# A change to a kernel

A Trainium2 kernel in raw Bass. Each change is traced through the code before it is run; then its result is given, and at the end why.

## The inputs

From the reference program:

~~~python
kernel_name = 'mk_dlrm_tower_d1_rec_r8_6693c5'
~~~

The reference program's inputs, by name, type and shape:

~~~text
r_dense_t: float32 [512, 256]
ids: int32 [512, 26]
tbl_0: float32 [12500, 64]
tbl_1: float32 [1000, 64]
tbl_2: float32 [12500, 64]
tbl_3: float32 [1000, 64]
tbl_4: float32 [1000, 64]
tbl_5: float32 [1000, 64]
tbl_6: float32 [12500, 64]
tbl_7: float32 [125000, 64]
tbl_8: float32 [1250, 64]
tbl_9: float32 [125000, 64]
tbl_10: float32 [125000, 64]
tbl_11: float32 [1250, 64]
tbl_12: float32 [12500, 64]
tbl_13: float32 [1250, 64]
tbl_14: float32 [12500, 64]
tbl_15: float32 [1000, 64]
tbl_16: float32 [1250, 64]
tbl_17: float32 [1250, 64]
tbl_18: float32 [1250, 64]
tbl_19: float32 [12500, 64]
tbl_20: float32 [1250, 64]
tbl_21: float32 [1250, 64]
tbl_22: float32 [1250, 64]
tbl_23: float32 [12500, 64]
tbl_24: float32 [12500, 64]
tbl_25: float32 [1250, 64]
W_top1: float32 [768, 512]
b_top1: float32 [512]
W_top2: float32 [512, 256]
b_top2: float32 [256]
W_top3: float32 [256, 1]
L0_rec_Wd: float32 [128, 256]
L0_rec_gd: float32 [128]
L0_rec_bd: float32 [128]
L0_rec_Ws: float32 [128, 64]
L0_rec_gs: float32 [128]
L0_rec_bs: float32 [128]
L0_rec_Wsi: float32 [32, 26]
L0_rec_gsi: float32 [32]
L0_rec_bsi: float32 [32]
L0_rec_Wl: float32 [512, 528]
L0_rec_gl: float32 [512]
L0_rec_bl: float32 [512]
~~~

## The kernel

This version passes the check below.

~~~python
from contextlib import ExitStack
import numpy as np
import concourse.bass as bass
from concourse import mybir
F32 = mybir.dt.float32
BF16 = mybir.dt.bfloat16
I32 = mybir.dt.int32
U32 = mybir.dt.uint32
ALU = mybir.AluOpType
ACT = mybir.ActivationFunctionType
AX = mybir.AxisListType
P = 128
BATCH, NT, D = 512, 26, 64
DENSE, E, PROJ = 256, 128, 32
MAXD, KEEP = 512, 384
F1, F2 = 512, 256
EPS = 1e-5
GROUPS = BATCH // P
HALF = P // 2
CHUNKS = HALF * NT // P
UNITS = 4
UB = HALF // UNITS
UNIT_CHUNKS = [range(0, 4), range(4, 7), range(7, 10), range(10, 13)]
COLS = PROJ + 2
SQ = PROJ // 8
SLOTS = PROJ // 4 + 1
LAST = SLOTS - 1
PAIR_SLOTS = [*range(SQ), LAST]
WS = len(PAIR_SLOTS)
SUMS = PROJ + COLS
NPAIR = (PROJ + 1) * PROJ // 2
PCH = 5
ZK, DK = KEEP // P, DENSE // P
MT1, MT2 = F1 // P, F2 // P
OT = MAXD // P
def a_pieces():
    out, off = [], 0
    for k in range(UNITS):
        unit = []
        for c in range(CHUNKS):
            lo = max(UB * k, (P * c) // NT)
            hi = min(UB * k + UB - 1, (P * c + P - 1) // NT)
            if lo <= hi:
                unit.append((c, lo, hi, off))
                off += hi - lo + 1
        out.append(unit)
    return out, off
PIECES, AB = a_pieces()
COL = {}
NCOL = 0
for _name, _n in (("wsT", E), ("ident", P), ("blk", P), ("eps", 1), ("gsr", E), ("gd", 1), ("bd", 1), ("gl", ZK),
                  ("bl", ZK), ("b1", MT1), ("b2", MT2), ("w3", MT2), ("grow", WS), ("gcol", WS), ("gI", PCH),
                  ("gJ", PCH), ("hI", PCH), ("hJ", PCH), ("one_row", 1), ("moved", SQ), ("own", AB),
                  ("wrow", CHUNKS * PROJ)):
    COL[_name] = (NCOL, NCOL + _n)
    NCOL += _n
PARTS = 3
BCOL = {}
NBCOL = 0
for _name, _n in (("bs", E), ("pick_bs", PARTS), ("pick_ws", PARTS), ("wsi", PROJ * NT)):
    BCOL[_name] = (NBCOL, NBCOL + _n)
    NBCOL += _n
def program(nc, t, out):
    ctx = ExitStack()
    with ctx:
        def sb(name, shape, dt=F32):
            return ctx.enter_context(nc.sbuf_tensor(name, shape, dt))
        def bank(name, shape):
            return ctx.enter_context(nc.psum_tensor(name, shape, F32))
        def sem(name):
            return ctx.enter_context(nc.semaphore(name))
        ids = sb("ids", [P, (GROUPS + 2) * 2 * CHUNKS], I32)
        cols = sb("cols", [P, NCOL])
        bcols = sb("bcols", [PARTS * PARTS, NBCOL])
        wdT = sb("wdT", [P, DK, E])
        denT = sb("denT", [P, DK, BATCH])
        w1d = sb("w1d", [P, DK, F1])
        w1z = sb("w1z", [P, ZK, F1])
        wf = sb("wf", [P, WS, MAXD])
        wlT = sb("wlT", [P, PCH, MAXD])
        ce = sb("ce", [P, 3, PCH, SUMS])
        w2 = sb("w2", [P, MT1, F2])
        loads = dict(ids=ids, cols=cols, late_cols=cols, bcols=bcols, wdT=wdT, denT=denT, w1d=w1d, w1z=w1z, wf=wf, wlT=wlT, ce=ce, w2=w2)
        early = COL["gsr"][0]
        first_loads = [("ids", [slice(None)]), ("cols", [slice(0, early)]), ("wdT", [slice(None)]), ("denT", [0, 1]),
                       ("late_cols", [slice(early, NCOL)]), ("w1d", [0, 1]), ("bcols", [slice(None)])]
        later_loads = [("ce", range(3)), ("wlT", range(PCH)), ("wf", range(WS)), ("w1z", range(ZK)),
                       ("w2", [slice(0, 2), slice(2, 4)])]
        count = {name: 16 * len(parts) for name, parts in first_loads + later_loads}
        def of(name):
            return cols[:, COL[name][0]:COL[name][1]]
        def col(name, i=0, p0=0, p1=P):
            return cols[p0:p1, COL[name][0] + i:COL[name][0] + i + 1]
        def bof(name):
            return bcols[:, BCOL[name][0]:BCOL[name][1]]
        ident = of("ident")
        base = ids[:, (GROUPS + 1) * 2 * CHUNKS:(GROUPS + 2) * 2 * CHUNKS]
        idx = sb("idx", [P, 2, 2 * CHUNKS], I32)
        mean = sb("mean", [P, 8])
        wsc = sb("wsc", [P, E])
        wse = sb("wse", [P, 2 * D])
        form = sb("form", [P, P])
        ypad = sb("ypad", [P, 2, E])
        nmean = sb("nmean", [P, CHUNKS])
        wcen = sb("wcen", [P, CHUNKS, PROJ])
        wbd = sb("wbd", [P, AB, PROJ])
        wdc = sb("wdc", [P, DK, E])
        jcol = sb("jcol", [P, PROJ])
        R9 = PARTS * PARTS
        whole = sb("whole", [R9, E + PROJ])
        split = sb("split", [R9, PARTS, E + PROJ], BF16)
        rest = sb("rest", [R9, 2, E + PROJ])
        bmean = sb("bmean", [R9, 2])
        bias_l = sb("bias_l", [P, E], BF16)
        picked = sb("picked", [R9, PROJ], BF16)
        bias_r = sb("bias_r", [P, UB, PROJ], BF16)
        xsq = sb("xsq", [P, GROUPS, E])
        xvar = sb("xvar", [P, GROUPS])
        xstd = sb("xstd", [P, GROUPS])
        xinv = sb("xinv", [P, GROUPS])
        xn = sb("xn", [P, GROUPS, E])
        xt = sb("xt", [P, BATCH])
        xone = sb("xone", [P, BATCH])
        dd = sb("dd", [P, MT1, BATCH])
        cm = sb("cm", [P, PCH, SUMS])
        cg = sb("cg", [P, 3, PCH])
        gg = sb("gg", [P, WS])
        fsum = sb("fsum", [P, WS])
        fmean = sb("fmean", [P, WS])
        emb = sb("emb", [P, CHUNKS, 2, D])
        embT = sb("embT", [P, 4, P])
        prod = sb("prod", [P, 4, P])
        var1 = sb("var1", [P, 8])
        std1 = sb("std1", [P, 8])
        inv1 = sb("inv1", [P, 8])
        embr = sb("embr", [P, CHUNKS, 2, D])
        aT = sb("aT", [P, UB * PROJ])
        sq = [sb(f"sq{h}", [P, UB * PROJ]) for h in range(2)]
        var2 = [sb(f"var2{h}", [P, UB]) for h in range(2)]
        std2 = [sb(f"std2{h}", [P, UB]) for h in range(2)]
        inv2 = [sb(f"inv2{h}", [P, UB]) for h in range(2)]
        u = [[sb(f"u{k}{h}", [P, UB, COLS]) for h in range(2)] for k in range(2)]
        zt = sb("zt", [P, SLOTS, P])
        zsq = sb("zsq", [P, MAXD])
        varz = sb("varz", [P, 1])
        stdz = sb("stdz", [P, 1])
        invz = sb("invz", [P, 1])
        zn = sb("zn", [P, KEEP])
        zT = sb("zT", [P, ZK, P])
        h1s = sb("h1s", [P, MT1, P])
        h1 = sb("h1", [P, MT1, P])
        h2 = sb("h2", [P, MT2, P])
        yrow = sb("yrow", [1, BATCH])
        first_root = sb("first_root", [P, 1])
        b_tr = bank("b_tr", [P, 4, P])
        b_t = bank("b_t", [P, 4, P])
        b_a = bank("b_a", [P, 512])
        b_y = [bank(f"b_y{h}", [P, UB * PROJ]) for h in range(2)]
        b_z = bank("b_z", [P, 2, 512])
        b_f = bank("b_f", [P, OT, P])
        dd_banks = [b_y[0][:], b_y[1][:], b_z[:, 0, :], b_z[:, 1, :]]
        bf = b_f[:].rearrange("p a b -> p (a b)")
        loaded = {n: sem(f"loaded_{n}") for n in count}
        gathered = [sem(f"gathered_{c}") for c in range(CHUNKS)]
        idx_ready = sem("idx_ready")
        chunk_free = sem("chunk_free")
        set_up = sem("set_up")
        wsc_ready = sem("wsc_ready")
        wsc_turned = sem("wsc_turned")
        wse_ready = sem("wse_ready")
        square_done = sem("square_done")
        form_ready = sem("form_ready")
        wdc_ready = sem("wdc_ready")
        dense_done = sem("dense_done")
        xvar_ready = sem("xvar_ready")
        xstd_ready = sem("xstd_ready")
        xn_ready = sem("xn_ready")
        x_turned = sem("x_turned")
        xt_ready = sem("xt_ready")
        tiles_cleared = sem("tiles_cleared")
        tiles_set = sem("tiles_set")
        xsum_done = sem("xsum_done")
        xone_ready = sem("xone_ready")
        wbd_ready = sem("wbd_ready")
        ypad_ready = sem("ypad_ready")
        u_ones = sem("u_ones")
        cm_ready = sem("cm_ready")
        bs_placed = sem("bs_placed")
        bias_ready = sem("bias_ready")
        sum_rows_done = sem("sum_rows_done")
        sum_rows_ready = sem("sum_rows_ready")
        wf_ready = sem("wf_ready")
        wf_scaled = sem("wf_scaled")
        fmean_ready = sem("fmean_ready")
        gg_ready = sem("gg_ready")
        dd_done = sem("dd_done")
        dd_ready = sem("dd_ready")
        emb_turned = sem("emb_turned")
        embT_ready = sem("embT_ready")
        form_done = sem("form_done")
        prod_ready = sem("prod_ready")
        sum1_ready = sem("sum1_ready")
        var1_ready = sem("var1_ready")
        std1_ready = sem("std1_ready")
        inv1_ready = sem("inv1_ready")
        embr_ready = sem("embr_ready")
        a_done = sem("a_done")
        aT_ready = sem("aT_ready")
        y_done = sem("y_done")
        sq_ready = sem("sq_ready")
        var2_ready = sem("var2_ready")
        std2_ready = sem("std2_ready")
        inv2_ready = sem("inv2_ready")
        u_ready = sem("u_ready")
        gram_done = sem("gram_done")
        zt_ready = sem("zt_ready")
        zt_x_ready = sem("zt_x_ready")
        pairs_done = sem("pairs_done")
        zt_seen = sem("zt_seen")
        zt_moved = sem("zt_moved")
        move_seen = sem("move_seen")
        zt_packed = sem("zt_packed")
        varz_ready = sem("varz_ready")
        stdz_ready = sem("stdz_ready")
        invz_ready = sem("invz_ready")
        zn_ready = sem("zn_ready")
        z_turned = sem("z_turned")
        zT_ready = sem("zT_ready")
        h1_summed = sem("h1_summed")
        h1_done = sem("h1_done")
        h1_ready = sem("h1_ready")
        h2_done = sem("h2_done")
        h2_ready = sem("h2_ready")
        out_done = sem("out_done")
        yrow_ready = sem("yrow_ready")
        stored = sem("stored")
        block = ctx.enter_context(nc.Block())
        def wait(eng, s, value):
            if not isinstance(value, int) or value > 0:
                eng.wait_ge(s, value)
        def upto(s, k):
            return UNITS * s + k + 1
        def walk(eng, slot, after_first=None):
            for k in range(UNITS):
                slot(0, k, True, False)
            if after_first:
                after_first()
            with eng.Fori(1, GROUPS) as s:
                for k in range(UNITS):
                    slot(s, k, True, True)
            for k in range(UNITS):
                slot(GROUPS, k, False, True)
        def earlier(s, k, back, cur, prev):
            return (s, k - back, cur) if k >= back else (s - 1, k - back + UNITS, prev)
        def gram_copy(k, h, r):
            q = 32 * (2 * (k % 2) + h)
            n = SLOTS if r < COLS - PROJ else SLOTS - 1
            b0 = HALF * h + UB * k
            src = b_z[q:q + PROJ, :, 0:8 * COLS].rearrange("p t (g c) -> p t g c", c=COLS)[:, :, :, r:r + 4 * (n - 1) + 1:4]
            dst = zt[32 * r:32 * r + PROJ, 0:n, b0:b0 + UB].rearrange("p s (t g) -> p t g s", t=2)
            return dst, src
        @block.sync
        def _(sp):
            for n, parts in first_loads:
                for part in parts:
                    src = t["cols" if n == "late_cols" else n]
                    sp.dma_start(loads[n][:, part], src[:, part]).then_inc(loaded[n], 16)
            later = [(n, part) for n, parts in later_loads for part in parts]
            for i, (n, part) in enumerate(later):
                if i % 2 == 0:
                    sp.wait_ge(gathered[i // 2], 32)
                sp.dma_start(loads[n][:, part], t[n][:, part]).then_inc(loaded[n], 16)
            sp.wait_ge(yrow_ready, GROUPS + 1)
            sp.dma_start(out.rearrange("b o -> o b"), yrow[0:1, :]).then_inc(stored, 16)
            sp.wait_ge(stored, 16)
        @block.gpsimd
        def _(pool):
            SPLIT = 7
            NI = 2 * CHUNKS
            for tile in (ypad[:], bias_l[:], bias_r[:], jcol[:], zt[:, LAST, :]):
                nc.gpsimd.memset(tile, 0.0).then_inc(tiles_cleared, 1)
            pool.wait_ge(tiles_cleared, 5)
            nc.gpsimd.memset(jcol[:, 0:1], 1.0).then_inc(tiles_set, 1)
            nc.gpsimd.memset(yrow[:], 0.0).then_inc(yrow_ready, 1)
            for k in range(2):
                for h in range(2):
                    nc.gpsimd.memset(u[k][h][:, :, PROJ + 1], 1.0).then_inc(tiles_set, 1)
            pool.wait_ge(loaded["ids"], count["ids"])
            def index(s, late, count):
                lo, hi = (0, 2 * SPLIT) if not late else (2 * SPLIT, NI)
                at = bass.ds(s * NI + lo, hi - lo) if not isinstance(s, int) else slice(s * NI + lo, s * NI + hi)
                nc.gpsimd.tensor_tensor(idx[:, late, lo:hi], ids[:, at], base[:, lo:hi], ALU.add).then_inc(idx_ready, 1)
                pool.wait_ge(idx_ready, count)
            def gather(s, chunks, late):
                for c in chunks:
                    k = next(k for k in range(UNITS) if c in UNIT_CHUNKS[k])
                    if not isinstance(s, int):
                        pool.wait_ge(embr_ready, upto(s - 1, k))
                        pool.sem_inc(chunk_free, 1)
                    for h in range(2):
                        nc.gpsimd.indirect_dma_start(
                            emb[:, c, h, :], None, t["table"],
                            bass.IndirectOffsetOnAxis(ap=idx[:, late, 2 * c + h:2 * c + h + 1].bitcast(U32), axis=0),
                        ).then_inc(gathered[c], 16)
            index(0, 0, 1)
            index(0, 1, 2)
            gather(0, range(SPLIT), 0)
            gather(0, range(SPLIT, CHUNKS), 1)
            for c in range(SPLIT):
                pool.wait_ge(gathered[c], 32)
            index(1, 0, 3)
            with pool.Fori(1, GROUPS) as s:
                gather(s, range(SPLIT), 0)
                for c in range(SPLIT, CHUNKS):
                    pool.wait_ge(gathered[c], 32 * s)
                index(s, 1, 2 * s + 2)
                gather(s, range(SPLIT, CHUNKS), 1)
                for c in range(SPLIT):
                    pool.wait_ge(gathered[c], 32 * s + 32)
                index(s + 1, 0, 2 * s + 3)
        @block.tensor
        def _(pe):
            pe.wait_ge(wsc_ready, 1)
            nc.tensor.transpose(b_tr[:, 0, :], wsc[:], ident).then_inc(wsc_turned, 1)
            pe.wait_ge(wse_ready, 1)
            nc.tensor.matmul(b_t[:, 0, :], wse[:], wse[:], start=True, stop=True).then_inc(square_done, 1)
            pe.wait_ge(form_ready, 1)
            def dense_product():
                pe.wait_ge(wdc_ready, 1)
                pe.wait_ge(loaded["denT"], count["denT"])
                for g in range(GROUPS):
                    for i in range(DK):
                        mm = nc.tensor.matmul(b_f[:, g, :], denT[:, i, P * g:P * g + P], wdc[:, i, :], start=(i == 0), stop=(i == DK - 1))
                mm.then_inc(dense_done, 1)
            def first_layer_dense(blocks):
                pe.wait_ge(loaded["w1d"], count["w1d"])
                for m in blocks:
                    for i in range(DK):
                        mm = nc.tensor.matmul(dd_banks[m], w1d[:, i, P * m:P * m + P], denT[:, i, :], start=(i == 0), stop=(i == DK - 1))
                    mm.then_inc(dd_done, 1)
            def turn_x():
                pe.wait_ge(xn_ready, 1)
                for g in range(GROUPS):
                    mm = nc.tensor.transpose(b_f[:, g, :], xn[:, g, :], ident)
                mm.then_inc(x_turned, 1)
            def sum_x():
                pe.wait_ge(tiles_set, 1)
                pe.wait_ge(xt_ready, 1)
                nc.tensor.matmul(b_a[64:96, :], jcol[:], xt[:], start=True, stop=True).then_inc(xsum_done, 1)
            def sum_rows():
                pe.wait_ge(cm_ready, 1)
                pe.wait_ge(loaded["wlT"], count["wlT"])
                for c in range(PCH):
                    mm = nc.tensor.matmul(bf[0:SUMS], cm[:, c, :], wlT[:, c, :], start=(c == 0), stop=(c == PCH - 1))
                mm.then_inc(sum_rows_done, 1)
            def gram(s, k, h, prev):
                U = upto(s, k)
                pe.wait_ge(u_ready, 4 * U - 2 + 2 * h)
                if not prev and k == 0 and h == 0:
                    pe.wait_ge(tiles_set, 5)
                    pe.wait_ge(dd_ready, MT1)
                wait(pe, zt_ready, 2 * U - 5 + h)
                q = 32 * (2 * (k % 2) + h)
                uu = u[k % 2][h]
                for g in range(UB):
                    mm = nc.tensor.matmul(b_z[q:q + PROJ, g // 8, COLS * (g % 8):COLS * (g % 8) + COLS],
                                          uu[:, g, 0:PROJ], uu[:, g, :], start=True, stop=True)
                mm.then_inc(gram_done, 1)
            def slot(s, k, cur, prev):
                ms, mk, m_on = earlier(s, k, 1, cur, prev)
                gs_, gk, g_on = earlier(s, k, 2, cur, prev)
                if cur:
                    for i, c in enumerate(UNIT_CHUNKS[k]):
                        pe.wait_ge(gathered[c], 32 * (s + 1))
                        mm = nc.tensor.transpose(b_tr[:, i, :], emb[:, c].rearrange("p h d -> p (h d)"), ident)
                    mm.then_inc(emb_turned, 1)
                if m_on:
                    if not prev and k == 1:
                        pe.wait_ge(wbd_ready, 1)
                        pe.wait_ge(xone_ready, 1)
                    pe.wait_ge(embr_ready, upto(ms, mk))
                    for i, (c, lo, hi, off) in enumerate(PIECES[mk]):
                        nb = hi - lo + 1
                        o = (lo - UB * mk) * PROJ
                        mm = nc.tensor.matmul(b_a[:, o:o + nb * PROJ], embr[:, c].rearrange("p h d -> p (h d)"),
                                              wbd[:, off:off + nb, :].rearrange("p b q -> p (b q)"),
                                              start=(i == 0), stop=(i == len(PIECES[mk]) - 1), skip_group_check=True)
                    mm.then_inc(a_done, 1)
                if prev and k == 3:
                    pe.wait_ge(zn_ready, s)
                    for i in range(ZK):
                        mm = nc.tensor.transpose(b_f[:, i, :], zn[:, P * i:P * i + P], ident)
                    mm.then_inc(z_turned, 1)
                if cur:
                    pe.wait_ge(embT_ready, upto(s, k))
                    wait(pe, prod_ready, upto(s, k) - 1)
                    for i, c in enumerate(UNIT_CHUNKS[k]):
                        mm = nc.tensor.matmul(b_t[:, i, :], embT[:, i, :], form[:], start=True, stop=True)
                    mm.then_inc(form_done, 1)
                if g_on:
                    gram(gs_, gk, 0, prev)
                if prev and k == 3:
                    pe.wait_ge(loaded["w1z"], count["w1z"])
                    pe.wait_ge(zT_ready, s)
                    for m in range(MT1):
                        for i in range(ZK):
                            mm = nc.tensor.matmul(b_f[:, m, :], w1z[:, i, P * m:P * m + P], zT[:, i, :], start=(i == 0), stop=(i == ZK - 1))
                    mm.then_inc(h1_done, 1)
                if m_on:
                    if not prev and k == 1:
                        pe.wait_ge(ypad_ready, 1)
                        pe.wait_ge(bias_ready, 1)
                        pe.wait_ge(tiles_set, 1)
                        pe.wait_ge(dd_ready, 2)
                    pe.wait_ge(aT_ready, upto(ms, mk))
                    wait(pe, u_ready, 4 * upto(ms, mk) - 4)
                    for h in range(2):
                        nc.tensor.matmul(b_y[h][:], ypad[:, h, :], aT[:], start=True, stop=False)
                        nc.tensor.matmul(b_y[h][:], bias_l[:], bias_r[:].rearrange("p a b -> p (a b)"), start=False, stop=True).then_inc(y_done, 1)
                if prev and k == 2:
                    pe.wait_ge(zt_packed, s)
                    pe.wait_ge(zt_x_ready, s)
                    pe.wait_ge(yrow_ready, s)
                    pe.wait_ge(wf_ready, WS)
                    for i, slot_ in enumerate(PAIR_SLOTS):
                        mm = nc.tensor.matmul(bf, zt[:, slot_, :], wf[:, i, :], start=(i == 0), stop=(i == WS - 1))
                    mm.then_inc(pairs_done, 1)
                if prev and k == 3:
                    pe.wait_ge(loaded["w2"], count["w2"])
                    pe.wait_ge(h1_ready, s)
                    for m in range(MT2):
                        for i in range(MT1):
                            mm = nc.tensor.matmul(b_a[:, P * m:P * m + P], w2[:, i, P * m:P * m + P], h1[:, i, :], start=(i == 0), stop=(i == MT1 - 1))
                    mm.then_inc(h2_done, 1)
                if g_on:
                    gram(gs_, gk, 1, prev)
                if prev and k == 3:
                    pe.wait_ge(h2_ready, s)
                    for i in range(MT2):
                        mm = nc.tensor.matmul(b_f[0:1, 0, :], col("w3", i), h2[:, i, :], start=(i == 0), stop=(i == MT2 - 1))
                    mm.then_inc(out_done, 1)
                if cur and not prev:
                    if k == 0:
                        sum_x()
                        first_layer_dense([2, 3])
                    if k == 2:
                        sum_rows()
            dense_product()
            first_layer_dense([0, 1])
            turn_x()
            walk(pe, slot)
        @block.scalar
        def _(act):
            act.wait_ge(loaded["cols"], count["cols"])
            nc.scalar.activation(first_root[:], col("eps"), ACT.Sqrt)
            act.wait_ge(wsc_turned, 1)
            nc.scalar.copy(wse[:], b_tr[:, 0, :]).then_inc(wse_ready, 1)
            def x_std():
                act.wait_ge(dense_done, 1)
                for g in range(GROUPS):
                    nc.scalar.activation(xsq[:, g, :], b_f[:, g, :], ACT.Square, accum_out=xvar[:, g:g + 1]).then_inc(xvar_ready, 1)
                act.wait_ge(xvar_ready, GROUPS)
                nc.scalar.activation(xstd[:], xvar[:], ACT.Sqrt, scale=1.0 / E, bias=col("eps")).then_inc(xstd_ready, 1)
            def first_layer_dense(blocks):
                act.wait_ge(loaded["late_cols"], count["late_cols"])
                for m in blocks:
                    act.wait_ge(dd_done, m + 1)
                    nc.scalar.activation(dd[:, m, :], dd_banks[m], ACT.Identity, bias=col("b1", m)).then_inc(dd_ready, 1)
            def x_columns():
                act.wait_ge(x_turned, 1)
                nc.scalar.activation(xt[:], bf, ACT.Identity, scale=col("gd"), bias=col("bd")).then_inc(xt_ready, 1)
            def pair_rows_scale(slots):
                act.wait_ge(loaded["wf"], count["wf"])
                act.wait_ge(gg_ready, 1)
                for i in slots:
                    nc.scalar.activation(wf[:, i, :], wf[:, i, :], ACT.Identity, scale=gg[:, i:i + 1],
                                         accum_out=fsum[:, i:i + 1]).then_inc(wf_scaled, 1)
            def pair_rows_centre(slots):
                act.wait_ge(fmean_ready, 1)
                for i in slots:
                    nc.scalar.activation(wf[:, i, :], wf[:, i, :], ACT.Identity, bias=fmean[:, i:i + 1]).then_inc(wf_ready, 1)
            def copy_gram(s, k, h):
                act.wait_ge(gram_done, 2 * upto(s, k) - 1 + h)
                if k == 0 and h == 0 and (not isinstance(s, int) or s > 0):
                    act.wait_ge(pairs_done, s)
                for r in range(4):
                    ins = nc.scalar.copy(*gram_copy(k, h, r))
                ins.then_inc(zt_ready, 1)
            def second_root(s, k, h):
                act.wait_ge(var2_ready, 2 * upto(s, k) - 1 + h)
                nc.scalar.activation(std2[h][:], var2[h][:], ACT.Sqrt, scale=1.0 / PROJ, bias=col("eps")).then_inc(std2_ready, 1)
            def slot(s, k, cur, prev):
                ms, mk, m_on = earlier(s, k, 1, cur, prev)
                gs_, gk, g_on = earlier(s, k, 2, cur, prev)
                hs, hk, h_on = earlier(s, k, 3, cur, prev)
                if cur:
                    n = len(UNIT_CHUNKS[k])
                    act.wait_ge(emb_turned, upto(s, k))
                    nc.scalar.copy(embT[:, 0:n, :], b_tr[:, 0:n, :]).then_inc(embT_ready, 1)
                if g_on and k != 3:
                    second_root(gs_, gk, 1)
                if m_on:
                    act.wait_ge(a_done, upto(ms, mk))
                    nc.scalar.copy(aT[:], b_a[:]).then_inc(aT_ready, 1)
                if prev and k == 3:
                    act.wait_ge(z_turned, s)
                    for i in range(ZK):
                        ins = nc.scalar.activation(zT[:, i, :], b_f[:, i, :], ACT.Identity, scale=col("gl", i), bias=col("bl", i))
                    ins.then_inc(zT_ready, 1)
                if h_on and hk == 0:
                    copy_gram(hs, hk, 0)
                    at = slice(P * hs, P * hs + P) if isinstance(hs, int) else bass.ds(P * hs, P)
                    if not prev:
                        act.wait_ge(tiles_set, 1)
                        act.wait_ge(xone_ready, 1)
                    nc.scalar.copy(zt[64:96, LAST, :], xone[64:96, at]).then_inc(zt_x_ready, 1)
                if h_on:
                    copy_gram(hs, hk, 1)
                if g_on and gk > 0:
                    copy_gram(gs_, gk, 0)
                if cur:
                    n = 2 * len(UNIT_CHUNKS[k])
                    act.wait_ge(var1_ready, upto(s, k))
                    nc.scalar.activation(std1[:, 0:n], var1[:, 0:n], ACT.Sqrt).then_inc(std1_ready, 1)
                if prev and k == 3:
                    act.wait_ge(h1_summed, s)
                    nc.scalar.activation(h1[:], h1s[:], ACT.Relu).then_inc(h1_ready, 1)
                if m_on:
                    for h in range(2):
                        act.wait_ge(y_done, 2 * upto(ms, mk) - 1 + h)
                        nc.scalar.activation(sq[h][:], b_y[h][:], ACT.Square).then_inc(sq_ready, 1)
                    second_root(ms, mk, 0)
                    if k == 2:
                        second_root(ms, mk, 1)
                if prev and k == 2:
                    act.wait_ge(pairs_done, s)
                    nc.scalar.activation(zsq[:], bf, ACT.Square, accum_out=varz[:]).then_inc(varz_ready, 1)
                    act.wait_ge(varz_ready, s)
                    nc.scalar.activation(stdz[:], varz[:], ACT.Sqrt, scale=1.0 / MAXD, bias=col("eps")).then_inc(stdz_ready, 1)
                if prev and k == 3:
                    act.wait_ge(h2_done, s)
                    for m in range(MT2):
                        ins = nc.scalar.activation(h2[:, m, :], b_a[:, P * m:P * m + P], ACT.Relu, bias=col("b2", m))
                    ins.then_inc(h2_ready, 1)
                if cur and not prev:
                    if k == 0:
                        first_layer_dense([2, 3])
                    if k == 2:
                        pair_rows_scale(range(SQ))
                    if k == 3:
                        pair_rows_centre(range(SQ))
            x_std()
            first_layer_dense([0, 1])
            x_columns()
            walk(act, slot)
        @block.vector
        def _(dve):
            step = [0]
            def done(ins):
                step[0] += 1
                ins.then_inc(set_up, 1)
                dve.wait_ge(set_up, step[0])
            def ready(ins, s):
                ins.then_inc(s, 1)
                dve.wait_ge(s, 1)
            v = nc.vector
            dve.wait_ge(loaded["cols"], count["cols"])
            done(v.tensor_reduce(mean[:, 0:1], of("wsT"), AX.X, ALU.add))
            done(v.tensor_scalar(mean[:, 1:2], mean[:, 0:1], -1.0 / E, None, ALU.mult))
            ready(v.tensor_scalar(wsc[:], of("wsT"), mean[:, 1:2], None, ALU.add), wsc_ready)
            dve.wait_ge(loaded["wdT"], count["wdT"])
            done(v.tensor_reduce(mean[:, 2:4], wdT[:], AX.X, ALU.add))
            done(v.tensor_scalar(mean[:, 4:6], mean[:, 2:4], -1.0 / E, None, ALU.mult))
            for i in range(DK):
                ins = v.tensor_scalar(wdc[:, i, :], wdT[:, i, :], mean[:, 4 + i:5 + i], None, ALU.add)
            ready(ins, wdc_ready)
            dve.wait_ge(square_done, 1)
            ready(v.scalar_tensor_tensor(out=form[:], in0=b_t[:, 0, :], scalar=1.0 / E, in1=of("blk"), op0=ALU.mult, op1=ALU.mult), form_ready)
            dve.wait_ge(loaded["late_cols"], count["late_cols"])
            wrow = of("wrow").rearrange("p (c q) -> p c q", q=PROJ)
            done(v.tensor_reduce(nmean[:], wrow, AX.X, ALU.add))
            done(v.tensor_scalar(nmean[:], nmean[:], -1.0 / PROJ, None, ALU.mult))
            done(v.tensor_tensor(wcen[:], wrow, nmean[:].unsqueeze(2).broadcast_to([P, CHUNKS, PROJ]), ALU.add))
            for unit in PIECES:
                for c, lo, hi, off in unit:
                    nb = hi - lo + 1
                    ins = v.tensor_tensor(wbd[:, off:off + nb, :], wcen[:, c:c + 1, :].broadcast_to([P, nb, PROJ]),
                                          cols[:, COL["own"][0] + off:COL["own"][0] + off + nb].unsqueeze(2).broadcast_to([P, nb, PROJ]), ALU.mult)
            ready(ins, wbd_ready)
            def projection_weights():
                dve.wait_ge(tiles_set, 1)
                gsr = COL["gsr"]
                for h in range(2):
                    p = slice(64 * h, 64 * h + 64)
                    ins = v.tensor_tensor(ypad[p, h, :], wsc[p, :], cols[p, gsr[0]:gsr[1]], ALU.mult)
                ready(ins, ypad_ready)
                dve.wait_ge(loaded["bcols"], count["bcols"])
                v.tensor_copy(whole[:, 0:E], bof("bs")).then_inc(bs_placed, 1)
                wsum = whole[:, E:E + PROJ]
                done(v.tensor_reduce(wsum, bof("wsi").rearrange("p (q n) -> p q n", n=NT), AX.X, ALU.add))
                done(v.tensor_reduce(bmean[:, 0:1], wsum, AX.X, ALU.add))
                done(v.tensor_scalar(bmean[:, 1:2], bmean[:, 0:1], -1.0 / PROJ, None, ALU.mult))
                done(v.tensor_scalar(wsum, wsum, bmean[:, 1:2], None, ALU.add))
                dve.wait_ge(bs_placed, 1)
                done(v.tensor_copy(split[:, 0, :], whole[:]))
                done(v.tensor_tensor(rest[:, 0, :], whole[:], split[:, 0, :], ALU.subtract))
                done(v.tensor_copy(split[:, 1, :], rest[:, 0, :]))
                done(v.tensor_tensor(rest[:, 1, :], rest[:, 0, :], split[:, 1, :], ALU.subtract))
                done(v.tensor_copy(split[:, 2, :], rest[:, 1, :]))
                both = ((slice(0, E), "pick_bs", bias_l[0:R9, :]), (slice(E, E + PROJ), "pick_ws", picked[:]))
                for w, pick, dst in both:
                    ins = v.tensor_scalar(dst, split[:, 0, w], bof(pick)[:, 0:1], None, ALU.mult)
                done(ins)
                for j in (1, 2):
                    for w, pick, dst in both:
                        ins = v.scalar_tensor_tensor(out=dst, in0=split[:, j, w], scalar=bof(pick)[:, j:j + 1], in1=dst,
                                                     op0=ALU.mult, op1=ALU.add)
                    done(ins)
                ready(v.tensor_copy(bias_r[0:R9], picked[:].unsqueeze(1).broadcast_to([R9, UB, PROJ])), bias_ready)
            def x_scale():
                dve.wait_ge(xstd_ready, 1)
                done(v.reciprocal(xinv[:], xstd[:]))
                v.tensor_tensor(xn[:], b_f[:], xinv[:].unsqueeze(2).broadcast_to([P, GROUPS, E]), ALU.mult).then_inc(xn_ready, 1)
            def x_rows():
                dve.wait_ge(xsum_done, 1)
                ready(v.tensor_scalar(xone[64:96, :], b_a[64:96, :], col("one_row", 0, 64, 96), None, ALU.add), xone_ready)
            def sum_coefficients():
                ready(v.tensor_tensor(gg[:], of("gcol"), of("grow"), ALU.mult), gg_ready)
                dve.wait_ge(loaded["ce"], count["ce"])
                v.tensor_tensor(cg[:, 0, :], of("gI"), of("hJ"), ALU.mult)
                v.tensor_tensor(cg[:, 1, :], of("gJ"), of("hI"), ALU.mult)
                done(v.tensor_tensor(cg[:, 2, :], of("hI"), of("hJ"), ALU.mult))
                for c in range(PCH):
                    ins = v.tensor_scalar(cm[:, c, :], ce[:, 0, c, :], cg[:, 0, c:c + 1], None, ALU.mult)
                done(ins)
                for j in (1, 2):
                    for c in range(PCH):
                        ins = v.scalar_tensor_tensor(out=cm[:, c, :], in0=ce[:, j, c, :], scalar=cg[:, j, c:c + 1], in1=cm[:, c, :],
                                                     op0=ALU.mult, op1=ALU.add)
                    if j == 1:
                        done(ins)
                ready(ins, cm_ready)
            def pair_means():
                dve.wait_ge(wf_scaled, SQ)
                v.tensor_scalar(fmean[:, 0:SQ], fsum[:, 0:SQ], -1.0 / MAXD, None, ALU.mult).then_inc(fmean_ready, 1)
            def last_pair_rows():
                r, L = slice(0, SUMS), slice(WS - 1, WS)
                dve.wait_ge(sum_rows_done, 1)
                done(v.scalar_tensor_tensor(out=wf[r, WS - 1, :], in0=wf[r, WS - 1, :], scalar=gg[r, L], in1=bf[r], op0=ALU.mult, op1=ALU.add))
                done(v.tensor_reduce(fsum[:, L], wf[:, WS - 1, :], AX.X, ALU.add))
                done(v.tensor_scalar(fmean[:, L], fsum[:, L], -1.0 / MAXD, None, ALU.mult))
                v.tensor_scalar(wf[:, WS - 1, :], wf[:, WS - 1, :], fmean[:, L], None, ALU.add).then_inc(wf_ready, 1)
            def slot(s, k, cur, prev):
                ms, mk, m_on = earlier(s, k, 1, cur, prev)
                gs_, gk, g_on = earlier(s, k, 2, cur, prev)
                if prev and k == 2:
                    dve.wait_ge(zt_ready, 2 * UNITS * s)
                    dve.sem_inc(zt_seen, 1)
                    v.stream_shuffle(zt[:, SQ:2 * SQ, :], zt[:, SQ:2 * SQ, :], [16 + i % 16 for i in range(32)]).then_inc(zt_moved, 1)
                    dve.wait_ge(zt_moved, s)
                    dve.sem_inc(move_seen, 1)
                    v.copy_predicated(zt[:, 0:SQ, :], of("moved").bitcast(U32).unsqueeze(2).broadcast_to([P, SQ, P]),
                                      zt[:, SQ:2 * SQ, :]).then_inc(zt_packed, 1)
                if cur and not prev and k == 3:
                    pair_means()
                if cur:
                    c0, n = UNIT_CHUNKS[k][0], len(UNIT_CHUNKS[k])
                    U = upto(s, k)
                    src = emb[:, c0:c0 + n]
                    dve.wait_ge(form_done, U)
                    v.tensor_tensor(prod[:, 0:n, :], b_t[:, 0:n, :], src.rearrange("p c h d -> p c (h d)"), ALU.mult).then_inc(prod_ready, 1)
                    dve.wait_ge(prod_ready, U)
                    v.tensor_reduce(var1[:, 0:2 * n], prod[:, 0:n, :].rearrange("p c (h d) -> p (c h) d", h=2), AX.X, ALU.add).then_inc(sum1_ready, 1)
                    dve.wait_ge(sum1_ready, U)
                    v.tensor_scalar(var1[:, 0:2 * n], var1[:, 0:2 * n], 0.0, EPS, ALU.max, ALU.add).then_inc(var1_ready, 1)
                    dve.wait_ge(std1_ready, U)
                    v.reciprocal(inv1[:, 0:2 * n], std1[:, 0:2 * n]).then_inc(inv1_ready, 1)
                    dve.wait_ge(inv1_ready, U)
                    v.tensor_tensor(embr[:, c0:c0 + n].rearrange("p c h d -> p (c h) d"), src.rearrange("p c h d -> p (c h) d"),
                                    inv1[:, 0:2 * n].unsqueeze(2).broadcast_to([P, 2 * n, D]), ALU.mult).then_inc(embr_ready, 1)
                if prev and k == 3:
                    dve.wait_ge(h1_done, s)
                    at = slice(P * (s - 1), P * s) if isinstance(s, int) else bass.ds(P * (s - 1), P)
                    v.tensor_tensor(h1s[:], b_f[:], dd[:, :, at], ALU.add).then_inc(h1_summed, 1)
                if m_on:
                    if not prev and k == 1:
                        dve.wait_ge(xt_ready, 1)
                    for h in range(2):
                        N = 2 * upto(ms, mk) - 1 + h
                        dve.wait_ge(sq_ready, N)
                        v.tensor_reduce(var2[h][:], sq[h][:].rearrange("p (b q) -> p b q", q=PROJ), AX.X, ALU.add).then_inc(var2_ready, 1)
                    for h in range(2):
                        N = 2 * upto(ms, mk) - 1 + h
                        uu = u[mk % 2][h]
                        dve.wait_ge(std2_ready, N)
                        v.reciprocal(inv2[h][:], std2[h][:]).then_inc(inv2_ready, 1)
                        b0 = P * ms + HALF * h + UB * mk
                        at = slice(b0, b0 + UB) if isinstance(ms, int) else bass.ds(b0, UB)
                        v.tensor_copy(uu[:, :, PROJ], xt[:, at]).then_inc(u_ready, 1)
                        dve.wait_ge(inv2_ready, N)
                        v.tensor_tensor(uu[:, :, 0:PROJ], b_y[h][:].rearrange("p (b q) -> p b q", q=PROJ),
                                        inv2[h][:].unsqueeze(2).broadcast_to([P, UB, PROJ]), ALU.mult).then_inc(u_ready, 1)
                if prev and k == 2:
                    dve.wait_ge(stdz_ready, s)
                    v.reciprocal(invz[:], stdz[:]).then_inc(invz_ready, 1)
                    dve.wait_ge(invz_ready, s)
                    v.tensor_scalar(zn[:], bf[:, 0:KEEP], invz[:], None, ALU.mult).then_inc(zn_ready, 1)
                if prev and k == 3:
                    dve.wait_ge(out_done, s)
                    at = slice(P * (s - 1), P * s) if isinstance(s, int) else bass.ds(P * (s - 1), P)
                    v.tensor_copy(yrow[0:1, at], b_f[0:1, 0, :]).then_inc(yrow_ready, 1)
                if cur and not prev:
                    if k == 0:
                        x_rows()
                    if k == 1:
                        sum_coefficients()
                    if k == 3:
                        last_pair_rows()
            x_scale()
            projection_weights()
            walk(dve, slot)
def shape_constants():
    rows = [12500, 1000, 12500, 1000, 1000, 1000, 12500, 125000, 1250, 125000, 125000, 1250, 12500, 1250, 12500, 1000,
            1250, 1250, 1250, 12500, 1250, 1250, 1250, 12500, 12500, 1250]
    first = np.concatenate([[0], np.cumsum(rows)[:-1]]).astype(np.int32)
    f = np.arange(CHUNKS * P)
    row_b, row_n = (f // NT).reshape(CHUNKS, P), (f % NT).reshape(CHUNKS, P)
    return first, row_b, row_n
def lay_out(inputs):
    g = {k: np.asarray(v) for k, v in inputs.items()}
    first, row_b, row_n = shape_constants()
    a = {}
    a["table"] = np.concatenate([g[f"tbl_{i}"] for i in range(NT)], axis=0)
    ids = g["ids"].reshape(GROUPS, 2, HALF, NT)
    joined = ids[:, :, row_b, row_n].transpose(3, 0, 2, 1).reshape(P, -1)
    base = np.repeat(first[row_n].T[:, :, None], 2, axis=2).reshape(P, -1)
    a["ids"] = np.ascontiguousarray(np.concatenate([joined, np.zeros_like(base), base], axis=1))
    wsi = g["L0_rec_Wsi"]
    a["wdT"] = np.ascontiguousarray(g["L0_rec_Wd"].T.reshape(DK, P, E).transpose(1, 0, 2))
    a["denT"] = np.ascontiguousarray(g["r_dense_t"].T.reshape(DK, P, BATCH).transpose(1, 0, 2))
    wl, gsi, bsi = g["L0_rec_Wl"], g["L0_rec_gsi"], g["L0_rec_bsi"]
    ti, tj = np.tril_indices(PROJ + 1, k=-1)
    pair = {(int(i), int(j)): n for n, (i, j) in enumerate(zip(ti, tj))}
    wf = np.zeros((4, PROJ, WS, MAXD), np.float32)
    grow, gcol = np.ones((2, 4, PROJ, WS), np.float32)
    moved = np.zeros((4, PROJ, SQ), np.float32)
    M = PROJ // 2
    for c in range(M):
        s, r = c // 4, c % 4
        for p in range(PROJ):
            i, j = (M + c, M + p) if p < c else (p, c)
            moved[r, p, s] = p < c
            grow[r, p, s], gcol[r, p, s] = gsi[i], gsi[j]
            if i > j:
                wf[r, p, s] = wl[:, pair[i + 1, j + 1]]
    for p in range(PROJ):
        wf[0, p, WS - 1] = wl[:, pair[p + 1, 0]]
        grow[0, p, WS - 1] = gsi[p]
    a["wf"] = wf.reshape(P, WS, MAXD)
    wlT = np.zeros((PCH * P, MAXD), np.float32)
    wlT[:NPAIR] = wl.T
    a["wlT"] = np.ascontiguousarray(wlT.reshape(PCH, P, MAXD).transpose(1, 0, 2))
    ce = np.zeros((3, PCH * P, P), np.float32)
    n = np.arange(NPAIR)
    real = tj > 0
    ce[0, n[real], 32 + ti[real] - 1] = 1.0
    ce[1, n[real], 32 + tj[real] - 1] = 1.0
    ce[1, n[~real], 64] = 1.0
    ce[2, n[real], 65] = E
    a["ce"] = np.ascontiguousarray(ce.reshape(3, PCH, P, P).transpose(2, 0, 1, 3)[:, :, :, :SUMS])
    w1 = np.concatenate([g["W_top1"][:KEEP], g["W_top1"][MAXD:]], axis=0)
    w1 = w1.reshape(ZK + DK, P, F1).transpose(1, 0, 2)
    a["w1z"], a["w1d"] = np.ascontiguousarray(w1[:, :ZK]), np.ascontiguousarray(w1[:, ZK:])
    a["w2"] = np.ascontiguousarray(g["W_top2"].reshape(MT1, P, F2).transpose(1, 0, 2))
    cols = np.zeros((P, NCOL), np.float32)
    def put(name, values):
        cols[:, COL[name][0]:COL[name][1]] = values
    put("wsT", np.concatenate([g["L0_rec_Ws"].T] * 2, axis=0))
    put("ident", np.eye(P))
    put("blk", np.kron(np.eye(2), np.ones((D, D))))
    put("gsr", g["L0_rec_gs"])
    put("wrow", wsi.T[row_n].transpose(1, 0, 2).reshape(P, -1))
    own = np.zeros((P, AB), np.float32)
    for unit in PIECES:
        for c, lo, hi, off in unit:
            own[:, off:off + hi - lo + 1] = row_b[c][:, None] == np.arange(lo, hi + 1)
    put("own", own)
    put("gd", g["L0_rec_gd"].reshape(P, 1))
    put("bd", g["L0_rec_bd"].reshape(P, 1))
    put("gl", g["L0_rec_gl"][:KEEP].reshape(ZK, P).T)
    put("bl", g["L0_rec_bl"][:KEEP].reshape(ZK, P).T)
    put("b1", g["b_top1"].reshape(MT1, P).T)
    put("b2", g["b_top2"].reshape(MT2, P).T)
    put("w3", g["W_top3"].reshape(MT2, P).T)
    put("grow", grow.reshape(P, WS))
    put("gcol", gcol.reshape(P, WS))
    put("moved", moved.reshape(P, SQ))
    def pairs(values, x_value):
        full = np.zeros(PCH * P, np.float32)
        full[:NPAIR] = values
        full[:NPAIR][x_value[0]] = x_value[1]
        return full.reshape(PCH, P).T
    never = np.zeros(NPAIR, bool)
    put("gI", pairs(gsi[ti - 1], (never, 0.0)))
    put("hI", pairs(bsi[ti - 1], (never, 0.0)))
    put("gJ", pairs(gsi[np.maximum(tj, 1) - 1], (~real, 1.0)))
    put("hJ", pairs(bsi[np.maximum(tj, 1) - 1], (~real, 0.0)))
    put("eps", EPS)
    cols[65, COL["one_row"][0]] = 1.0
    a["cols"] = cols
    bcols = np.zeros((PARTS * PARTS, NBCOL), np.float32)
    bcols[:, BCOL["bs"][0]:BCOL["bs"][1]] = g["L0_rec_bs"]
    bcols[:, BCOL["wsi"][0]:BCOL["wsi"][1]] = wsi.reshape(-1)
    for i in range(PARTS):
        for j in range(PARTS):
            bcols[PARTS * i + j, BCOL["pick_bs"][0] + i] = 1.0
            bcols[PARTS * i + j, BCOL["pick_ws"][0] + j] = 1.0
    a["bcols"] = bcols
    return a
def kernel(**inputs):
    import concourse.bacc as _bacc
    from concourse.bass_utils import run_bass_kernel_spmd as _run
    arrays = lay_out(inputs)
    nc = _bacc.Bacc("TRN2", target_bir_lowering=False, num_devices=1)
    t = {n: nc.dram_tensor("in_" + n, v.shape, mybir.dt.from_np(v.dtype), kind="ExternalInput").ap() for n, v in arrays.items()}
    out = nc.dram_tensor("out", (BATCH, 1), F32, kind="ExternalOutput").ap()
    program(nc, t, out)
    r = _run(nc, [{"in_" + n: v for n, v in arrays.items()}], core_ids=[0])
    return r.results[0]["out"]
~~~

## The check

Each version is built for the chip and then run in the instruction-level simulator with its race detector on. The run must end, and the outputs must be finite and agree with the reference within bounds. A version can fail by a data race, a semaphore race, a deadlock, NaN or inf, wrong values, a read of memory that it has not written, or a refusal by the build. The simulator fills memory that was never written with NaN and refuses most reads of bytes that still belong to an earlier tile.

## Change 1, to the kernel above

~~~diff
--- before.py
+++ after.py
@@ -159,6 +159,7 @@
         b_z = bank("b_z", [P, 2, 512])
         b_f = bank("b_f", [P, OT, P])
         dd_banks = [b_y[0][:], b_y[1][:], b_z[:, 0, :], b_z[:, 1, :]]
+        h1_banks = [b_tr, b_f]
         bf = b_f[:].rearrange("p a b -> p (a b)")
         loaded = {n: sem(f"loaded_{n}") for n in count}
         gathered = [sem(f"gathered_{c}") for c in range(CHUNKS)]
@@ -353,6 +354,9 @@
                 for c in range(PCH):
                     mm = nc.tensor.matmul(bf[0:SUMS], cm[:, c, :], wlT[:, c, :], start=(c == 0), stop=(c == PCH - 1))
                 mm.then_inc(sum_rows_done, 1)
+            def keep_warm(n):
+                for i in range(n):
+                    nc.tensor.matmul(b_t[:].rearrange("p a b -> p (a b)"), bias_l[:], bias_r[:].rearrange("p a b -> p (a b)"), start=True, stop=True)
             def gram(s, k, h, prev):
                 U = upto(s, k)
                 pe.wait_ge(u_ready, 4 * U - 2 + 2 * h)
@@ -391,6 +395,8 @@
                     for i in range(ZK):
                         mm = nc.tensor.transpose(b_f[:, i, :], zn[:, P * i:P * i + P], ident)
                     mm.then_inc(z_turned, 1)
+                    if not cur:
+                        keep_warm(5)
                 if cur:
                     pe.wait_ge(embT_ready, upto(s, k))
                     wait(pe, prod_ready, upto(s, k) - 1)
@@ -401,11 +407,14 @@
                     gram(gs_, gk, 0, prev)
                 if prev and k == 3:
                     pe.wait_ge(loaded["w1z"], count["w1z"])
-                    pe.wait_ge(zT_ready, s)
+                    pe.wait_ge(zT_ready, ZK * s)
                     for m in range(MT1):
                         for i in range(ZK):
-                            mm = nc.tensor.matmul(b_f[:, m, :], w1z[:, i, P * m:P * m + P], zT[:, i, :], start=(i == 0), stop=(i == ZK - 1))
-                    mm.then_inc(h1_done, 1)
+                            mm = nc.tensor.matmul(h1_banks[m // 2][:, m, :], w1z[:, i, P * m:P * m + P], zT[:, i, :], start=(i == 0), stop=(i == ZK - 1))
+                        if m % 2 == 1:
+                            mm.then_inc(h1_done, 1)
+                    if not cur:
+                        keep_warm(5)
                 if m_on:
                     if not prev and k == 1:
                         pe.wait_ge(ypad_ready, 1)
@@ -425,15 +434,19 @@
                     for i, slot_ in enumerate(PAIR_SLOTS):
                         mm = nc.tensor.matmul(bf, zt[:, slot_, :], wf[:, i, :], start=(i == 0), stop=(i == WS - 1))
                     mm.then_inc(pairs_done, 1)
+                    if not cur:
+                        keep_warm(8)
                 if prev and k == 3:
                     pe.wait_ge(loaded["w2"], count["w2"])
-                    pe.wait_ge(h1_ready, s)
+                    pe.wait_ge(h1_ready, 2 * s)
                     for m in range(MT2):
                         for i in range(MT1):
                             mm = nc.tensor.matmul(b_a[:, P * m:P * m + P], w2[:, i, P * m:P * m + P], h1[:, i, :], start=(i == 0), stop=(i == MT1 - 1))
                     mm.then_inc(h2_done, 1)
                 if g_on:
                     gram(gs_, gk, 1, prev)
+                if not cur and k < 2:
+                    keep_warm((8, 12)[k])
                 if prev and k == 3:
                     pe.wait_ge(h2_ready, s)
                     for i in range(MT2):
@@ -505,8 +518,7 @@
                 if prev and k == 3:
                     act.wait_ge(z_turned, s)
                     for i in range(ZK):
-                        ins = nc.scalar.activation(zT[:, i, :], b_f[:, i, :], ACT.Identity, scale=col("gl", i), bias=col("bl", i))
-                    ins.then_inc(zT_ready, 1)
+                        nc.scalar.activation(zT[:, i, :], b_f[:, i, :], ACT.Identity, scale=col("gl", i), bias=col("bl", i)).then_inc(zT_ready, 1)
                 if h_on and hk == 0:
                     copy_gram(hs, hk, 0)
                     at = slice(P * hs, P * hs + P) if isinstance(hs, int) else bass.ds(P * hs, P)
@@ -523,8 +535,9 @@
                     act.wait_ge(var1_ready, upto(s, k))
                     nc.scalar.activation(std1[:, 0:n], var1[:, 0:n], ACT.Sqrt).then_inc(std1_ready, 1)
                 if prev and k == 3:
-                    act.wait_ge(h1_summed, s)
-                    nc.scalar.activation(h1[:], h1s[:], ACT.Relu).then_inc(h1_ready, 1)
+                    for m in (0, 2):
+                        act.wait_ge(h1_summed, 2 * s - 1 + m // 2)
+                        nc.scalar.activation(h1[:, m:m + 2, :], h1s[:, m:m + 2, :], ACT.Relu).then_inc(h1_ready, 1)
                 if m_on:
                     for h in range(2):
                         act.wait_ge(y_done, 2 * upto(ms, mk) - 1 + h)
@@ -679,9 +692,10 @@
                     v.tensor_tensor(embr[:, c0:c0 + n].rearrange("p c h d -> p (c h) d"), src.rearrange("p c h d -> p (c h) d"),
                                     inv1[:, 0:2 * n].unsqueeze(2).broadcast_to([P, 2 * n, D]), ALU.mult).then_inc(embr_ready, 1)
                 if prev and k == 3:
-                    dve.wait_ge(h1_done, s)
                     at = slice(P * (s - 1), P * s) if isinstance(s, int) else bass.ds(P * (s - 1), P)
-                    v.tensor_tensor(h1s[:], b_f[:], dd[:, :, at], ALU.add).then_inc(h1_summed, 1)
+                    for m in (0, 2):
+                        dve.wait_ge(h1_done, 2 * s - 1 + m // 2)
+                        v.tensor_tensor(h1s[:, m:m + 2, :], h1_banks[m // 2][:, m:m + 2, :], dd[:, m:m + 2, at], ALU.add).then_inc(h1_summed, 1)
                 if m_on:
                     if not prev and k == 1:
                         dve.wait_ge(xt_ready, 1)
~~~

### Trace

1. Hunks in order.
- `h1_banks = [b_tr, b_f]`: a list of two existing banks.
- `keep_warm(n)`: n matmuls from `bias_l`, `bias_r` into all of `b_t`, with no semaphore.
- PE slot 3, after the `zn` transposes: `keep_warm(5)` if not `cur`.
- PE h1 block: wait `zT_ready` at `ZK * s`, outputs to `h1_banks[m // 2][:, m, :]`, `h1_done` twice per group, then `keep_warm(5)` if not `cur`.
- PE slot 2: `keep_warm(8)`. PE h2: wait `h1_ready` at `2 * s`. PE slots 0 and 1 of the tail: 8 and 12 warm matmuls.
- ACT: each `zT` activation increments `zT_ready`; the h1 Relu is split in halves.
- DVE: the `h1s` add is split in halves, each with its own `h1_done` wait.

2. Counts for the four semaphores. The prev slots run with s = 1, 2, 3 in the loop and s = 4 in the tail.
- `zT_ready`: ZK = 3 per group, so 3, 6, 9, 12. The wait is 3, 6, 9, 12, reached only once all three activations have finished.
- `h1_done`: increments after m = 1 and m = 3, so 2 per group. DVE waits `2 * s - 1 + m // 2`: s = 1 gives 1 and 2; s = 3 gives 5 and 6; s = 4 gives 7 and 8.
- `h1_summed`: 2 per group, ACT waits 1, 2, then 7, 8 on the last.
- `h1_ready`: 2 per group, PE waits 2, 4, 6, 8.
All counts match. Each semaphore has one incrementing engine; the Trainium skill's TensorE page states that matmuls start and complete in program order, and its PSUM page calls the ScalarE and VectorE queues strict FIFO. So `h1_done` at 1 also covers m = 0, and value 2s-1 cannot come from the second half.

3. Is `b_tr` free when h1 blocks 0 and 1 are written at s = 1? PE's slot 3 first transposes chunks 10 to 12 into `b_tr[:, 0:3]`. ACT reads them in `nc.scalar.copy(embT[:, 0:n, :], b_tr[:, 0:n, :])` and increments `embT_ready`. PE then runs `pe.wait_ge(embT_ready, upto(s, k))`, value 8 at s = 1, inside the `if cur` form block that precedes h1. The copy is finished. At s = 4 there is no new transpose, and the same wait at value 16 was passed in slot (3, 3). Both cases are ordered.

4. Can the next transposes overwrite `b_tr` before DVE reads it? The next writer is slot (s+1, 0). Before leaving slot (s, 3), PE waits `h1_ready` at 2s. ACT raises that after `h1_summed` reaches 2s, and DVE raises `h1_summed` after both adds, including the one that reads `b_tr[:, 0:2, :]`. The chain closes the write-after-read. Within slot 3 itself, after h1, PE writes only `b_y`, `b_a`, `b_z` and `b_f`, or `b_t` in the tail.

5. Bank overlap between halves. After `h1_done` reaches 2s-1, DVE reads `b_tr` while PE writes m = 2, 3 into `b_f[:, 2:4, :]`. These are different tensors of one bank each, so no collision. DVE's second add waits for 2s, after the last `b_f` matmul. PE's next write into `b_f` is the `w3` product, after `h2_ready` and after `h1_ready` at 2s, hence after DVE's read. ACT's reads of `b_f` for `zT` precede the PE wait at 3s.

6. Do the indices agree? m = 0, 1 write `b_tr` columns 0 and 1; DVE with m = 0 reads `h1_banks[0][:, 0:2, :]`. m = 2, 3 write `b_f` columns 2 and 3; DVE with m = 2 reads `h1_banks[1][:, 2:4, :]`. `dd[:, m:m+2, at]` has shape [128, 2, 128], matching `h1s[:, m:m+2, :]`. Only written elements are read. The start flags clear a bank's bits, but each accumulation of three matmuls finishes before the next begins, so no partial sum is lost: m = 1's start comes after m = 0 is complete.

7. SBUF reuse. `h1s` at s+1: DVE waited `out_done` s earlier, which follows `h2_ready` s, `h2_done` s and `h1_ready` 2s, so ACT's reads are done. `h1` at s+1: ACT waited `h2_done` s before its `h2` activations, so PE's reads are over. `zT` at s+1: the same `h2_done` s comes after PE's h1 matmuls. ACT reads half 0 of `h1s` while DVE writes half 1; the bytes are disjoint.

8. `keep_warm` operands. `bias_l` is bf16 [128, 128], `bias_r` flattened is [128, 16 * 32 = 512], and the output is [128, 512] fp32 = 2048 bytes, one bank. Both operands are cleared by gpsimd in full, their first 9 rows are written by DVE, and PE passed `bias_ready` 1 and `tiles_set` 1 in slot (0, 1). `tiles_set` at 1 comes after gpsimd waited for `tiles_cleared` 5, so the zeros are in. Nothing writes these tiles afterwards. The values are finite.

9. Is `b_t` free in the tail? The last reader is DVE's `prod` in slot (3, 3). The first `keep_warm` is at the end of slot (4, 0). There `m_on` is true with ms = 3, mk = 3, and PE has waited `embr_ready` at 16, which DVE raises after `prod_ready` 16. No later reader of `b_t` exists: `cur` is False for all tail slots. Several warm matmuls write the same bytes in turn, all on PE, whose matmuls complete in program order and in one full-array tile. Could they disturb an open accumulation? Each call stands after a finished group, and `b_t` holds no other group.

10. Could a cycle of waits arise? In slot (s, 3), PE issues both h1 halves without waiting on DVE in between. DVE adds each half after its unit-3 work, which needs `form_done` (issued before h1) and `std1_ready`. ACT issues `std1` before the Relu, and the `zT` activations need only `z_turned` and an earlier `aT` copy. PE's `aT_ready` and `u_ready` waits before h2 are unchanged. In the tail the warm matmuls have no waits. No cycle appears.

11. Wait expressions. `2 * s - 1 + m // 2` and `ZK * s` are linear in the loop variable, as are `2 * upto(ms, mk) - 1 + h` and `32 * s` already used. `m` is a Python integer.

12. Weighing. No fault was found. The riskiest new access is h1 in `b_tr`, which the transposes share. It is closed on one side by `pe.wait_ge(embT_ready, upto(s, k))` and on the other by `pe.wait_ge(h1_ready, 2 * s)`. The second risk is warm writes into `b_t`, closed by the `embr_ready` wait at 16. The forecast is that the version passes.

Verdict before the run: it passes the check (chance of passing: 94 in 100).

### Result

The version passed the check.

## Why change 1 passed

A near version failed with a data race:

~~~text
PsumBankConflict: PSUM bank conflict (core 0): DVE READ(b_f) and the earlier PE WRITE(b_f) both use PSUM bank 7, partitions 0-31, and nothing orders them: the earlier instruction is PE instruction #328 and engine DVE is only synchronized with PE instructions through #322.
Prior Instruction I-869 :  PE Matmult out=[dt.float32@b_f_set+384:[[512, 128], [1, 128]]] in=[dt.float32@zT_set+256:[[384, 128], [1, 128]], dt.float32@w1z_set+1408:[[1536, 128], [1, 128]]] start_tensor_calc=False stop_tensor_calc=True tile_size=(128, 128) tile_position=(0, 0)  update:S[h1_done]++1
[cut]
~~~

From that version to this one:

~~~diff
--- before.py
+++ after.py
@@ -160,4 +160,5 @@
         b_f = bank("b_f", [P, OT, P])
         dd_banks = [b_y[0][:], b_y[1][:], b_z[:, 0, :], b_z[:, 1, :]]
+        h1_banks = [b_tr, b_f]
         bf = b_f[:].rearrange("p a b -> p (a b)")
         loaded = {n: sem(f"loaded_{n}") for n in count}
@@ -356,5 +357,5 @@
             def keep_warm(n):
                 for i in range(n):
-                    nc.tensor.matmul(b_tr[:].rearrange("p a b -> p (a b)"), bias_l[:], bias_r[:].rearrange("p a b -> p (a b)"), start=True, stop=True)
+                    nc.tensor.matmul(b_t[:].rearrange("p a b -> p (a b)"), bias_l[:], bias_r[:].rearrange("p a b -> p (a b)"), start=True, stop=True)
             def gram(s, k, h, prev):
                 U = upto(s, k)
@@ -410,5 +411,5 @@
                     for m in range(MT1):
                         for i in range(ZK):
-                            mm = nc.tensor.matmul(b_f[:, m, :], w1z[:, i, P * m:P * m + P], zT[:, i, :], start=(i == 0), stop=(i == ZK - 1))
+                            mm = nc.tensor.matmul(h1_banks[m // 2][:, m, :], w1z[:, i, P * m:P * m + P], zT[:, i, :], start=(i == 0), stop=(i == ZK - 1))
                         if m % 2 == 1:
                             mm.then_inc(h1_done, 1)
@@ -695,5 +696,5 @@
                     for m in (0, 2):
                         dve.wait_ge(h1_done, 2 * s - 1 + m // 2)
-                        v.tensor_tensor(h1s[:, m:m + 2, :], b_f[:, m:m + 2, :], dd[:, m:m + 2, at], ALU.add).then_inc(h1_summed, 1)
+                        v.tensor_tensor(h1s[:, m:m + 2, :], h1_banks[m // 2][:, m:m + 2, :], dd[:, m:m + 2, at], ALU.add).then_inc(h1_summed, 1)
                 if m_on:
                     if not prev and k == 1:
~~~

The delicate place is the overlap that splitting `h1_done` creates. DVE starts its first add at `dve.wait_ge(h1_done, 2 * s - 1 + m // 2)` with m = 0, while PE may still run the six matmuls of m = 2 and 3. `h1_banks = [b_tr, b_f]`, used by both PE and DVE, puts those accesses in different banks.

In the near version both halves were in `b_f`. The message shows DVE synchronized through PE #322 and colliding with #328, the increment-carrying matmul at `b_f_set+384`, which is m = 3. Six matmuls lie after #322, as the loops give. Disjoint columns did not help. The rule is in the message, and the Trainium skill's PSUM page states it too: two engines must be kept apart by bank and quadrant, not by address.

Using `b_tr` brings two duties. `pe.wait_ge(embT_ready, upto(s, k))` orders ACT's read before h1, and `pe.wait_ge(h1_ready, 2 * s)` orders DVE's read before the next transposes. `keep_warm` also had to leave `b_tr` for `b_t`: in the tail, `keep_warm(5)` directly after h1 would otherwise be able to overwrite the first half before DVE reads it (not run).

On a chip. No chip run of this version is shown, and a pass in the simulator leaves that open.

The trace in hindsight. The forecast was right. Step 5 decided it, with steps 3 and 4 closing the reuse of `b_tr`. Recounted: `zT_ready` 3 to 12, `h1_done` 1, 2 up to 7, 8, `embT_ready` 8 at s = 1, and `embr_ready` 16 before the first tail `keep_warm`; all hold.

Step 10 is too narrow in "need only `z_turned` and an earlier `aT` copy": on ACT's queue the `embT` copy, with its `emb_turned` wait, also comes first for s = 1 to 3. PE issues those transposes before the `zn` ones, so no cycle follows.

The run settles the doubts about `b_tr`, `b_t` and the wait cycle for the simulator. No step rested on left-out lines.

To carry over. When one completion increment is split so that a reader starts on the first half while PE writes the second, check that the halves lie in different PSUM banks or quadrants. For a bank borrowed for this, check its earlier reader, its next writer and any filler matmuls that target it.
